# A change to a kernel

A Trainium2 kernel in raw Bass. Each change is traced through the code before it is run; then its result is given, and at the end why.

## The inputs

From the reference program:

~~~python
kernel_name = 'mk_metaformer_d2_conv_nhwc512_r4_d45907'
~~~

The reference program's inputs, by name, type and shape:

~~~text
x: float32 [8, 24, 24, 128]
L0_conv_wq_w: float32 [16, 128]
L0_conv_wq_b: float32 [16]
L0_conv_wk_w: float32 [16, 128]
L0_conv_wk_b: float32 [16]
L0_conv_wv_w: float32 [16, 128]
L0_conv_wv_b: float32 [16]
L0_conv_out_w: float32 [128, 16]
L0_conv_out_b: float32 [128]
L0_conv_w_bias_table: float32 [24, 24]
L0_ffn_router: float32 [128, 8]
L0_ffn_shared_gate: float32 [128, 64]
L0_ffn_shared_up: float32 [128, 64]
L0_ffn_shared_down: float32 [64, 128]
L0_ffn_W_gate: float32 [8, 128, 64]
L0_ffn_W_up: float32 [8, 128, 64]
L0_ffn_W_down: float32 [8, 64, 128]
L1_conv_Wq: float32 [128, 16]
L1_conv_Wk: float32 [128, 16]
L1_conv_Wv: float32 [128, 128]
L1_conv_gamma: float32 [1]
L1_ffn_switch_w: float32 [16, 128]
L1_ffn_switch_b: float32 [16]
L1_ffn_expert_w: float32 [16, 128, 128]
L1_ffn_expert_b: float32 [16, 128]
~~~

## The kernel

This version passes the check below. Parts that the changes do not touch are left out, as marked.

~~~python
from contextlib import ExitStack
import concourse.bass as bass
from concourse import mybir
F32 = mybir.dt.float32
F32R = mybir.dt.float32r
BF16 = mybir.dt.bfloat16
I32 = mybir.dt.int32
ALU = mybir.AluOpType
ACT = mybir.ActivationFunctionType
AX = mybir.AxisListType
B, S, C = 8, 24, 128
SS = S * S
N = B * SS
P = 128
NT = N // P
HID = 16
G96 = 4 * S
T96 = SS // G96
E2, H2 = 8, 64
NB2 = E2 // 2 + 1
# ... lines 21 to 24 left out
GT = 9
CH = 3 * P
HALF = SS // 2
NB_SS = -(-SS // P)
EPS_C, EPS_T = 1e-6, 1e-5
K_ID, K_TRI, K_ONE, K_DIAG, K_SEL, K_SGN, K_PRI, K_EB = 0, 128, 256, 384, 480, 992, 994, 1026
K_N = K_EB + 16
K_COLS = K_N + NT
class Steps:
    def __init__(self, eng, sem):
        self.eng, self.sem, self.base, self.n = eng, sem, 0, 0
    def did(self, ins):
        ins.then_inc(self.sem, 1)
        self.n += 1
    def wait(self):
        self.eng.wait_ge(self.sem, self.base + self.n)
# ... lines 41 to 46 left out
def metaformer_kernel(nc, A, out):
    ctx = ExitStack()
    with ctx:
        def sb(name, shape, dt=F32):
            return ctx.enter_context(nc.sbuf_tensor(name, shape, dt))
# ... lines 52 to 61 left out
        R = sb("R", [P, NT, C])
        konst = sb("konst", [P, K_COLS])
        ident = konst[:, K_ID:K_ID + P]
        xn = [sb(f"xn{p}", [P, GT, C]) for p in range(2)]
        NG = NT // GT
        st_all = sb("st", [P, NG, GT, 6])
        sm_all = sb("sm", [P, NG, 6, GT])
        rstd_all = sb("rstd", [P, NG, GT])
        st, sm, rstd = ([a[:, g] for g in range(NG)] for a in (st_all, sm_all, rstd_all))
        xTf = [sb(f"xTf{p}", [P, CH]) for p in range(2)]
# ... lines 72 to 78 stand in the diff
        slots = nc.dram_tensor("slots", [2 * SLOTS + N, C], F32, kind="Internal").ap()
        combine_w = nc.dram_tensor("combine_w", [E2, N], F32, kind="Internal").ap()
        def norm_stats(d, src, n, p, rows, eps, var_ok, mean=0.5):
            for t in range(n):
                ins = nc.vector.bn_stats(st[p][:rows, t, :], src[:, t, :])
            norm_moments(d, ins, n, p, rows, eps, var_ok, mean)
        def norm_moments(d, ins, n, p, rows, eps, var_ok, mean=0.5):
            moments(d, ins, st[p][:rows, 0:n, :], sm[p], n, rows, eps, var_ok, mean)
        def moments(d, ins, s, m, n, rows, eps, var_ok, mean):
            d.did(ins)
# ... lines 89 to 99 left out
            nc.vector.tensor_scalar(m[:rows, 5, :n], m[:rows, 3, :n], 1.0 / C, eps,
                                    ALU.mult, ALU.add).then_inc(var_ok, 1)
        NORM_STEPS = 7
        def norm_rstd(n, p, rows, rstd_ok):
            nc.gpsimd.tensor_tensor(rstd[p][:rows, :n], sm[p][:rows, 5, :n], neg_half[:rows, :n],
                                    ALU.pow).then_inc(rstd_ok, 1)
        def norm_apply(src, n, p, rows, xn_ok):
            for t in range(n):
                ins = nc.vector.tensor_scalar(xn[p][:rows, t, :], src[:, t, :], sm[p][:rows, 4, t:t + 1],
                                              rstd[p][:rows, t:t + 1], ALU.subtract, ALU.mult)
# ... lines 110 to 116 stand in the diff
        wstage = sb("wstage", [C, wcol + 2 * C])
        gu_w = [sb(f"gu_w{h}", [C, wcol + 2 * C], F32R) for h in range(2)]
        wd = sb("wd", [P, NB2, C])
# ... lines 120 to 122 left out
        gam = sb("gam", [P, 1])
        ew = sb("ew", [C, E1, C])
        eb = sb("eb", [P, E1, C])
# ... lines 126 to 132 stand in the diff
        local = ExitStack()
        ctx.callback(local.close)
        def lsb(name, shape, dt=F32):
            return local.enter_context(nc.sbuf_tensor(name, shape, dt))
        kvq = lsb("kvq", [G96, B, T96, 3 * HID])
        stage1 = ExitStack()
        ctx.callback(stage1.close)
        xall = stage1.enter_context(nc.sbuf_tensor("xall", [G96, B * T96, C], F32))
        NB1 = B * T96
        st1 = stage1.enter_context(nc.sbuf_tensor("st1", [G96, NB1, 6], F32))
# ... lines 143 to 157 left out
        ldt, ldk, ldo, ldr, lds = (sem(n) for n in "ldt ldk ldo ldr lds".split())
        with nc.Block() as block:
            @block.sync
            def _(sp):
                for b in range(B):
                    sp.dma_start(xall[:, T96 * b:T96 * (b + 1), :],
                                 A["x"][b].rearrange("(t r) w c -> (r w) t c", r=4)).then_inc(xa_in[b], 16)
                    if b == 0:
                        sp.dma_start(ident, A["konst"][:, K_ID:K_ID + P]).then_inc(ldi, 16)
                        sp.dma_start(wkvq[:], A["wkvq"]).then_inc(ldw, 16)
                    if b == 2:
                        sp.dma_start(bkvq[:], A["bkvq"].to_broadcast([G96, T96 * 3 * HID])).then_inc(ldb, 16)
                for k in range(4):
                    sp.dma_start(tabT[k * S:(k + 1) * S, :], A["tabT"]).then_inc(ldt, 16)
                sp.dma_start(konst[:, K_ID + P:], A["konst"][:, K_ID + P:]).then_inc(ldk, 16)
                sp.wait_ge(wo0, 1)
                sp.dma_start(wo[0:HID, :], A["woT"]).then_inc(ldo, 16)
                sp.dma_start(wo[32:33, :], A["ob"].rearrange("(o c) -> o c", o=1)).then_inc(ldo, 16)
                sp.dma_start(R[:], A["x"].rearrange("b h w c -> (b h w) c").rearrange(
                    "(t p) c -> p t c", p=P)).then_inc(ldr, 16)
                sp.dma_start(wstage[:], A["wstage"]).then_inc(lds, 16)
            @block.gpsimd
            def _(pool):
                nc.gpsimd.memset(wo[:], 0.0).then_inc(wo0, 1)
                nc.gpsimd.memset(neg_half[:], -0.5).then_inc(msk, 1)
                nc.gpsimd.memset(half1[:], -0.5).then_inc(msk, 1)
                nc.gpsimd.memset(ytok, 1.0).then_inc(msk, 1)
                pool.wait_ge(msk, 3)
                def add_bias(b):
                    pool.wait_ge(scl_ok, b + 1)
                    nc.gpsimd.tensor_tensor(kvq[:, b], scaled[b % 2][:].rearrange("p (t d) -> p t d", t=T96),
                                            bkvq[:].rearrange("p (t d) -> p t d", t=T96), ALU.add).then_inc(kvq_ok, 1)
# ... lines 190 to 201 left out
            def _(dve):
                d = Steps(dve, dve1)
                def variances(i):
                    for b in (2 * i, 2 * i + 1):
                        dve.wait_ge(xa_in[b], 16)
                        for t in range(T96 * b, T96 * (b + 1)):
                            ins = nc.vector.bn_stats(st1[:, t, :], xall[:, t, :])
# ... lines 209 to 221 left out
                def scale(b):
# ... lines 223 to 243 left out
            def _(pe):
# ... lines 245 to 268 left out
                nc.tensor.matmul(bank[7][:, :3 * HID], centre[:], wkvq[:], start=True, stop=True).then_inc(wc_ps, 1)
# ... lines 270 to 276 left out
            def _(act):
                def copy1(b):
# ... lines 279 to 281 left out
                    nc.scalar.activation(xaT[b % 2].rearrange("c (h n) -> c h n", h=2),
                                         psum[b % 2][:].rearrange("c (h n) -> c h n", h=2)[:, :, :HALF],
                                         ACT.Copy).then_inc(xaT_ok, 1)
                copy1(0)
                act.wait_ge(wc_ps, 1)
                nc.scalar.activation(wc[:], bank[7][:, :3 * HID], ACT.Copy).then_inc(wc_ok, 1)
# ... lines 288 to 298 left out
        mix_ps, qTs, y_ok, tok_ps, tok_ok = (sem(n) for n in "mix_ps qTs y_ok tok_ps tok_ok".split())
        y_in = sems("y_in")
        dve2 = sem("dve2")
        kv4 = kvq[:].rearrange("p b t (x d) -> p b t x d", x=3)
        split_h = sem("split_h")
        def btd(a):
# ... lines 305 to 310 stand in the diff
            @block.vector
            def _(dve):
# ... lines 313 to 315 left out
                for h in range(2):
                    nc.vector.tensor_tensor(half(ek, h), kv4[:, 4 * h:4 * h + 4, :, 0, :],
                                            kx[:].unsqueeze(1).to_broadcast([G96, 4, T96, HID]),
                                            ALU.subtract).then_inc(ksub, 1)
# ... lines 320 to 323 left out
                nc.vector.tensor_tensor(Wmix[:].rearrange("p (k i) -> p k i", k=4),
                                        konst[:G96, K_DIAG:K_DIAG + G96].rearrange("p (k i) -> p k i", k=4),
                                        tabT[:].unsqueeze(1).to_broadcast([G96, 4, S]), ALU.mult).then_inc(wmix, 1)
                for h in range(2):
                    dve.wait_ge(eks, h + 1)
                    nc.vector.tensor_tensor(half(ekv, h), half(ek, h), kv4[:, 4 * h:4 * h + 4, :, 1, :],
                                            ALU.mult).then_inc(ekvs, 1)
                for h in range(2):
# ... lines 332 to 337 left out
                    nc.vector.tensor_tensor(y[h], bank[3 * h + 1][:TD, :CH], m[:, 0], ALU.mult).then_inc(y_ok, 1)
            @block.scalar
            def _(act):
                act.wait_ge(ldt, 64)
                nc.scalar.activation(tabT[:], tabT[:], ACT.Exp).then_inc(tab, 1)
                nc.scalar.activation(btd(eq), kv4[:, :, :, 2, :], ACT.Exp, scale=-1.0).then_inc(eqs, 1)
                for h in range(2):
                    act.wait_ge(ksub, h + 1)
                    nc.scalar.activation(ek[:, 4 * h:4 * h + 4], ek[:, 4 * h:4 * h + 4], ACT.Exp).then_inc(eks, 1)
# ... lines 347 to 374 stand in the diff
                pe.wait_ge(dve2, 2)
                for h in range(2):
                    pe.wait_ge(ekvs, h + 1)
                    for b in range(4):
                        at = slice(b * G96, (b + 1) * G96)
                        nc.tensor.matmul(bank[3 * h][:TD, at], ek[:, 4 * h + b], Wmix[:], start=True, stop=True)
# ... lines 381 to 386 stand in the diff
        V = [sb(f"V{p}", [P, NB_SS, C + 1]) for p in range(2)]
        Q = [sb(f"Q{p}", [97, NB_SS * P], F32R) for p in range(3)]
# ... lines 389 to 401 left out
        xTH, xTL = wide1, wide2
        lm3, lg3 = sem("lm3"), sem("lg3")
        tr3, xt3, xl3 = (sem(n) for n in "tr3 xt3 xl3".split())
        dve3b, ex3, spl3, cps3, cH3, sl3 = (
            sem(n) for n in "dve3b ex3 spl3 cps3 cH3 sl3".split())
        wz3 = late_sem("wz3")
        cs, cin, cin0 = late_sems("cs", 3), late_sems("cin"), late_sem("cin_first")
# ... lines 409 to 415 stand in the diff
        CHUNKS = N // CH
        d8, ex8 = ([a[:, h * TH:(h + 1) * TH] for h in range(2)] for a in (
# ... lines 418 to 423 left out
        def first_max(d, v, oh, tmp, m):
            pri = konst[:, K_PRI:K_PRI + E2].unsqueeze(1).to_broadcast([P, TH, E2])
# ... lines 426 to 433 left out
        def choose(d, h, part):
            lg = lg2[:, h * TH:(h + 1) * TH, :]
            if part == 0:
                d.did(nc.vector.tensor_reduce(col[0][:], lg, AX.X, ALU.max))
                d.wait()
                nc.vector.tensor_tensor(d8[h], lg, wide(col[0]), ALU.subtract).then_inc(sl3, 1)
            elif part == 1:
                first_max(d, lg, w8[0], w8[2], col[0])
            elif part == 2:
                d.eng.wait_ge(sl3, h + 1)
# ... lines 444 to 450 left out
        def weigh(d, h):
            d.eng.wait_ge(ex3, h + 1)
# ... lines 453 to 457 left out
            nc.vector.tensor_tensor(weights[:, h * TH:(h + 1) * TH], w8[1][:], wide(col[1]),
                                    ALU.mult).then_inc(spl3, 1)
        cB = [pt_tiles[0][:, 0:E2 // 2, 0:CH], pt_tiles[1][:, 0:E2 // 2, P:P + CH]]
        def spread(sp, c, first=0, done=None):
            at = slice(CH * c, CH * (c + 1))
            by_half = combine_w[:, at].rearrange("(k two) n -> two k n", two=2)
            end = E2 // 2 if done is None else first + 1
            for half in range(2):
                sp.dma_start(cB[c % 2][H2 * half:H2 * (half + 1), first:end],
                             by_half[half:half + 1, first:end].to_broadcast([H2, end - first, CH])
                             ).then_inc(cin[c % 2] if done is None else done, 16)
        WB = (2, 3, 2, 3, 2) + EARLY * (4,)
        def store_weights(sp, first, end, done):
            at = slice(W_TILES[first][0] * P, W_TILES[end - 1][1] * P)
            sp.wait_ge(cH3, end)
            sp.dma_start(combine_w[:, at], cT[:, at]).then_inc(done, 16)
        def front_xT(n):
            return xTf[n % 2][:] if n < FRONT else sH[n % 2][:, :CH].bitcast(F32)
        def turn_bank(n):
            return bank[4 + n % 2 if n < FRONT else 4]
        def tiles3(n):
            return range(3 * n, 3 * n + 3)
# ... lines 480 to 488 stand in the diff
            nc.gpsimd.memset(zrow, 0.0).then_inc(z4, 1)
            pool.wait_ge(z4, 1)
            nc.gpsimd.memset(h4[0][H2:P], 0.0).then_inc(wz3, 1)
            pool.wait_ge(wz3, 2)
            rstd3(pool, 0)
# ... lines 494 to 499 stand in the diff
                                    bank[OUT_AT[n]][:, :CH].rearrange("p (t c) -> p t c", c=C),
                                    ALU.add).then_inc(tok_ok, 1)
        def stats3(dve, f, n):
            dve.wait_ge(tok_ok, n + 1)
# ... lines 504 to 510 stand in the diff
            nc.vector.tensor_tensor(xTL[:, at], turn_bank(n)[:, :CH], xTH[:, at].bitcast(F32),
                                    ALU.subtract).then_inc(xl3, 1)
        def keep_logits(dve, g):
# ... lines 514 to 526 stand in the diff
            for n in range(FRONT):
                residual3(dve, n)
                if n:
# ... lines 530 to 540 stand in the diff
            d = Steps(dve, dve3b)
# ... lines 542 to 564 stand in the diff
            if n >= 2:
                act.wait_ge(lm3, n - 1)
            nc.scalar.activation(front_xT(n), turn_bank(n)[:, :CH], ACT.Copy)
            nc.scalar.activation(xTH[:, CH * n:CH * (n + 1)], turn_bank(n)[:, :CH], ACT.Copy).then_inc(xt3, 1)
        def exponent3(act, h, at):
            act.wait_ge(sl3, h + 1)
# ... lines 571 to 576 stand in the diff
            normalised3(act, 2)
            for n in range(1, FRONT):
                copies3(act, n)
            exponent3(act, 0, 0)
        def weights_transposed(b):
            first, end = W_TILES[b]
            for t in range(first, end):
                last = nc.tensor.transpose(bank[WB[b]][:E2, (t - first) * P:(t - first + 1) * P], weights[:, t, :], ident)
            last.then_inc(cps3, 1)
        def project_out(pe, n):
            for t in range(3):
                last = nc.tensor.matmul(bank[OUT_AT[n]][:, t * P:(t + 1) * P],
                                        ytok[:, (3 * n + t) * P:(3 * n + t + 1) * P], wo[:],
# ... lines 590 to 599 stand in the diff
                pe.wait_ge(xl3, n)
            elif n >= 2:
                pe.wait_ge(xl3, n - 1)
            for t in tiles3(n):
                last = nc.tensor.transpose(turn_bank(n)[:, (t - 3 * n) * P:(t - 3 * n + 1) * P], xn[n // 3 % 2][:, t % GT, :], ident)
            last.then_inc(tr3, 1)
        def logits3(pe, n):
            pe.wait_ge(xt3, n + 1)
            if n >= FRONT:
                pe.wait_ge(xl3, n + 1)
# ... lines 610 to 614 left out
        def front_tensor(pe):
            pe.wait_ge(ldo, 32)
            for n in range(FRONT):
                if n in (0, CHUNKS // 2):
                    pe.wait_ge(y_in[n // (CHUNKS // 2)], 16 * T96)
# ... lines 620 to 637 stand in the diff
        y4 = [xTf[p][:] for p in range(2)]
        g_ps, u_ps, s_ok, t_ok, h_ok, dn, yS, zt, R_ok = (
            late_sem(n) for n in "g_ps u_ps s_ok t_ok h_ok dn yS zt R_ok".split())
# ... lines 641 to 646 left out
        hT, lT = wide1, wide2
# ... lines 648 to 657 left out
        def pair_unit(v):
            return v // (NB2 - 1) * NB2 + v % (NB2 - 1) + 1
# ... lines 660 to 664 left out
        JB = [(k * P, min(P, SS - k * P)) for k in range(NB_SS)]
        def energy_halves(u):
            return [j for j, (at, _) in enumerate(FIRST_E) if at == u]
# ... lines 668 to 681 stand in the diff
            sp.dma_start(K[q][0:64, :SS].bitcast(F32), sQK[n % 2][64:128, :].bitcast(F32)).then_inc(qk_in[n % 2], 16)
        def moe_gpsimd(pool):
                z = Steps(pool, k0)
# ... lines 685 to 692 left out
                for u in range(UNITS):
# ... lines 694 to 703 left out
                    nc.gpsimd.tensor_tensor(t4[v % 2], cB[c % 2][:, of_expert(u), :], s4[u % 2], ALU.mult).then_inc(t_ok, 1)
                    if u in RSTD3_AT:
                        rstd3(pool, RSTD3_AT[u])
                    elif u in RSTD_AT:
                        g = RSTD_AT.index(u)
                        pool.wait_ge(var5, g + 1)
                        norm_rstd(GT, g, P, rs5)
                    elif v > 8 and z.n < len(firsts) and u - 1 not in RSTD_AT:
                        ap, value = firsts[z.n]
                        pool.wait_ge(t_ok, v + 1)
                        z.did(nc.gpsimd.memset(ap.bitcast(F32), value))
                        z.wait()
# ... lines 716 to 721 stand in the diff
                sp.dma_start(ew[:], A["ew"]).then_inc(ld3, 16)
                sp.dma_start(eb[:], A["eb"].rearrange("(o e) c -> o e c", o=1).to_broadcast([P, E1, C])).then_inc(ld3, 16)
                sp.dma_start(ebr[:], A["eb"]).then_inc(ld3, 16)
# ... lines 725 to 728 left out
                store_weights(sp, 0, 1, cs[0])
                sp.wait_ge(cs[0], 16)
                spread(sp, 0, 0, cin0)
                spread(sp, 0, 1)
                store_weights(sp, 1, EARLY, cs[1])
                sp.wait_ge(cs[1], 16)
                spread(sp, 1)
# ... lines 736 to 744 stand in the diff
                        n = c - CHUNKS + 3
                        sp.wait_ge(k0, QK_FILLS)
                        sp.wait_ge(sth, 2 * (n + 1))
# ... lines 748 to 751 left out
        def moe_tensor(pe):
# ... lines 753 to 756 left out
                def feed(u):
# ... lines 758 to 764 left out
                    if not shared(u):
# ... lines 766 to 768 left out
                        else:
                            pe.wait_ge(cH3, EARLY)
                        product3(bank[2 + v % 2][:, :CH], slice((2 * k + 1) * P, (2 * k + 2) * P), tokens).then_inc(u_ps, 1)
                def down(u):
                    c, k = divmod(u, NB2)
# ... lines 774 to 781 stand in the diff
                    pe.wait_ge(xn5, 1)
                    if c:
                        pe.wait_ge(t_lo, c)
                    else:
                        pe.wait_ge(cH3, len(W_TILES))
                    for t in range(3):
                        last = nc.tensor.transpose(bank[4][:, t * P:(t + 1) * P], xn[0][:, 3 * c + t, :], ident)
                    last.then_inc(t_ps, 1)
                def first_qk(n, h):
# ... lines 791 to 798 left out
                    nc.tensor.matmul(o, gu_w[1][:, w], hT[:, at], start=False, stop=True).then_inc(qkh, 1)
                def first_energy(j):
# ... lines 801 to 807 left out
                    if b == 7:
                        pe.wait_ge(R_ok, u // NB2 - 1)
# ... lines 810 to 816 left out
                def back(c):
# ... lines 818 to 820 left out
                    else:
                        pe.wait_ge(tok_ok, CHUNKS)
                    if c < CHUNKS - 1 and halves_in(7, NB2 * (c + 1) + LAG + 1):
                        pe.wait_ge(eh_mx, halves_in(7, NB2 * (c + 1) + LAG + 1))
# ... lines 825 to 829 left out
                pe.wait_ge(tok_ok, 4)
                for u in range(UNITS + LAG):
# ... lines 832 to 835 left out
                    c, k = divmod(u - LAG - 1, NB2)
                    if k == 0 and c >= 1:
                        back(c - 1)
                    if u == 0:
                        pe.wait_ge(spl3, 1)
                        for b in range(EARLY):
# ... lines 842 to 857 stand in the diff
                        pe.wait_ge(spl3, 2)
                        pe.wait_ge(xl3, CHUNKS)
                        if b > EARLY:
                            pe.wait_ge(cH3, b)
                        weights_transposed(b)
                    if u in FIRST_T:
                        first_transposes(FIRST_T.index(u))
                    if u in FIRST_QK:
                        first_qk(*divmod(FIRST_QK.index(u), 2))
# ... lines 867 to 871 left out
        def moe_scalar(act):
                def silu(u):
                    act.wait_ge(g_ps, u + 1)
                    if u >= 2:
                        if shared(u - 2):
                            act.wait_ge(h_ok, u - 1)
                        else:
                            act.wait_ge(t_ok, pair(u - 2) + 1)
                    r = rows(u)
                    nc.scalar.activation(s4[u % 2][:r], bank[u % 2][:r, :CH], ACT.Silu).then_inc(s_ok, 1)
                def channels(c):
                    act.wait_ge(dn, NB2 * (c + 1))
                    if c >= 2:
                        act.wait_ge(zt, c - 1)
                    nc.scalar.activation(y4[c % 2], bank[5 + c % 2][:, :CH], ACT.Copy).then_inc(yS, 1)
                weights_copy(act, 0)
                silu(0)
                for b in range(1, EARLY):
                    weights_copy(act, b)
# ... lines 891 to 904 stand in the diff
                        c = FIRST_T.index(u)
                        act.wait_ge(t_ps, c + 1)
                        act.wait_ge(g_ps, 3 * NB2)
                        nc.scalar.activation(hT[:, c * CH:(c + 1) * CH], bank[4][:, :CH], ACT.Copy).then_inc(t_hi, 1)
                    if u in FIRST_QK:
                        j = FIRST_QK.index(u)
                        act.wait_ge(qkh, j + 1)
                        nc.scalar.activation(sH[j // 2][:, j % 2 * HALF:(j % 2 + 1) * HALF], bank[4][:, :HALF], ACT.Copy,
                                             scale=konst[:, K_SGN:K_SGN + 1]).then_inc(shh, 1)
                    if u == UNITS + 1:
                        act.wait_ge(mT, 1)
                        nc.scalar.activation(K[0][64:65, :SS], psum[1][0:1, :SS], ACT.Copy).then_inc(mH, 1)
# ... lines 917 to 919 left out
        def moe_vector(dve, d3, f3):
                def hidden(u):
                    if u >= 3:
                        dve.wait_ge(dn, u - 2)
                    if shared(u):
                        dve.wait_ge(s_ok, u + 1)
                        nc.vector.tensor_tensor(h4[u % 3][:H2], bank[u % 2][H2:P, :CH], s4[u % 2][:H2], ALU.mult).then_inc(h_ok, 1)
                    else:
                        dve.wait_ge(u_ps, pair(u) + 1)
                        dve.wait_ge(t_ok, pair(u) + 1)
                        nc.vector.tensor_tensor(h4[u % 3], bank[2 + pair(u) % 2][:, :CH], t4[pair(u) % 2],
                                                ALU.mult).then_inc(h_ok, 1)
# ... lines 932 to 936 left out
                def stats(g, part):
                    if part == 0:
                        dve.wait_ge(R_ok, 3 * (g + 1))
                    for t in range(3 * part, 3 * part + 3):
                        ins = nc.vector.bn_stats(st[g][:, t, :], R[:, GT * g + t, :])
                    if part == 2:
                        norm_moments(f, ins, GT, g, P, EPS_C, var5)
                def normalised(g, part):
                    if part == 0:
                        dve.wait_ge(rs5, g + 1)
                    for t in range(3 * part, 3 * part + 3):
                        ins = nc.vector.tensor_scalar(xn[g][:, t, :], R[:, GT * g + t, :], sm[g][:, 4, t:t + 1],
                                                      rstd[g][:, t:t + 1], ALU.subtract, ALU.mult)
                    if part == 2:
                        ins.then_inc(xn5, 1)
                def first_low(c):
                    dve.wait_ge(t_hi, c + 1)
                    at = slice(c * CH, (c + 1) * CH)
                    nc.vector.tensor_tensor(lT[:, at], bank[4][:, :CH], hT[:, at].bitcast(F32), ALU.subtract).then_inc(t_lo, 1)
                def first_stack(n, h):
                    dve.wait_ge(shh, 2 * n + h + 1)
                    at = slice(h * HALF, (h + 1) * HALF)
                    nc.vector.scalar_tensor_tensor(sQK[n][:, at], bank[4][:, :HALF], konst[:, K_SGN + 1:K_SGN + 2],
                                                   sH[n][:, at].bitcast(F32), ALU.mult, ALU.subtract).then_inc(sth, 1)
# ... lines 961 to 971 left out
                                            ALU.max).then_inc(mx0, 1)
                f = Steps(dve, dve5)
# ... lines 974 to 984 stand in the diff
                        if CHOOSE_AT[u] == 0:
                            dve.wait_ge(lg3, NG)
                        choose(d3, 1, CHOOSE_AT[u])
                    if u == WEIGH_AT:
                        weigh(d3, 1)
                    c, k = divmod(u - LAG - 2, NB2)
# ... lines 991 to 1005 left out
                    if u == UNITS - 7:
                        nc.vector.tensor_copy(tri[:], konst[:, K_TRI:K_TRI + P]).then_inc(k6, 1)
                        nc.vector.tensor_copy(ones[:], konst[:, K_ONE:K_ONE + P]).then_inc(k6, 1)
# ... lines 1009 to 1085 left out
        def i_blocks(n):
            g, odd = n // 2, n % 2
# ... lines 1088 to 1117 left out
        with nc.Block() as block:
            @block.gpsimd
            def _(pool):
                front_gpsimd(pool)
                moe_gpsimd(pool)
                for g in range(BEFORE, NG):
# ... lines 1124 to 1129 left out
                    for t in range(GT):
                        ins = nc.gpsimd.tensor_scalar(xn[p][:, t, :], R[:, GT * g + t, :], sm[p][:, 4, t:t + 1],
# ... lines 1132 to 1169 left out
            def _(sp):
# ... lines 1171 to 1202 left out
            def _(dve):
# ... lines 1204 to 1224 left out
                def attended(n, ks):
                    blocks = i_blocks(n)
                    dve.wait_ge(pv, NB_SS * n + ks[-1] + 1)
                    for k in ks:
                        _, m, _, lo = blocks[k]
# ... lines 1230 to 1233 left out
                    for k in ks:
                        _, m, tile, lo = blocks[k]
# ... lines 1236 to 1341 left out
                f3 = Steps(dve, dve3)
# ... lines 1343 to 1346 left out
                for n in range(B):
                    stats = n + 2 if n in (0, 1) else behind(n, 3)
                    for k in range(NB_SS):
# ... lines 1350 to 1355 left out
                        if stats is not None and k < 3:
# ... lines 1357 to 1362 left out
                            for t in range(3 * k, 3 * k + 3):
                                to = st[stats % 2][:, t, :] if stats < 2 or n < 2 else stT[:, t, :]
                                ins = nc.vector.bn_stats(to, R[:, GT * stats + t, :])
# ... lines 1366 to 1394 left out
                def stats_tail(first, end):
                    for t in range(first, end):
                        ins = nc.vector.bn_stats(stT[:, t - FIRST2, :], R[:, t, :])
# ... lines 1398 to 1421 left out
                def combine(part):
                    dve.wait_ge(ga8[part], 16 * 3)
                    for t in range(3 * part, 3 * part + 3):
                        ins = nc.vector.scalar_tensor_tensor(R[:, t, :], fetched[t // GT][:, t % GT, :], prob[:, t:t + 1],
# ... lines 1426 to 1454 left out
                def add_expert_bias(first, end, b, done, last=True):
                    dve.wait_ge(b9, done)
                    dve.wait_ge(s9, count)
                    ins = nc.vector.tensor_tensor(R[:, first:end, :], R[:, first:end, :],
# ... lines 1459 to 1497 left out
            def _(act):
# ... lines 1499 to 1516 left out
                for n in range(B):
                    g = behind(n, 4)
                    for k in range(NB_SS):
# ... lines 1520 to 1542 left out
                        if g is not None and k < 3:
# ... lines 1544 to 1546 left out
                            for t in range(3 * k, 3 * k + 3):
                                ins = nc.scalar.activation(xn_buffer(g)[:, t, :], R[:, GT * g + t, :], ACT.Identity,
                                                           bias=nmr[g % 2][:, t:t + 1], scale=rstd[g % 2][:, t:t + 1])
                            ins.then_inc(xn6, 1)
                        if k == 3 and 0 <= n < B:
# ... lines 1552 to 1554 left out
                            for kk, (_, m) in enumerate(JB):
                                at = kk // 4 * 512 + kk % 4 * C
                                ins = nc.scalar.activation(V[n % 2][:m, kk, :C], psum[2][:m, at:at + C], ACT.Copy,
                                                           scale=gam[:m])
# ... lines 1559 to 1568 left out
                def normalise_tail(c):
                    first, end = TAIL[c]
                    for t in range(first, end):
                        i = t - FIRST2
                        ins = nc.scalar.activation(tail_xn(t), R[:, t, :], ACT.Identity, bias=nmrT[:, i:i + 1],
                                                   scale=rstdT[:, i:i + 1])
# ... lines 1575 to 1618 left out
            def _(pe):
# ... lines 1620 to 1934 left out
~~~

## The check

Each version is built for the chip and then run in the instruction-level simulator with its race detector on. The run must end, and the outputs must be finite and agree with the reference within bounds. A version can fail by a data race, a semaphore race, a deadlock, NaN or inf, wrong values, a read of memory that it has not written, or a refusal by the build. The simulator fills memory that was never written with NaN and refuses most reads of bytes that still belong to an earlier tile. The race detector takes semaphore waits and drains, with what follows from them, as order. Queue order serves between TensorE's matmuls and transposes, except in the row-tile case below; on another engine it does not order a compute instruction's write after an earlier compute instruction's read, whatever the distance. It also counts as data races, when nothing orders them, two engines on one PSUM bank and 32-partition quadrant, reads included; two matmuls from different row tiles of one tiling mode into one bank and quadrant; and two Pool instructions in which different Q7 cores both read or both write the same 16 partitions, the cores being counted from each operand's start partition. A wait on an engine's compute instruction covers its earlier compute instructions. Most reads of SBUF or PSUM bytes last written under another tensor's name are refused, padding included.

## Change 1, to the kernel above

~~~diff
--- before.py
+++ after.py
@@ -72,7 +72,7 @@
         wide0 = sb("wide0", [P, 2 * NB_SS * NB_SS * P])
         wide1 = sb("wide1", [P, N], F32R)
         wide2 = sb("wide2", [P, N], F32R)
-        ytok = wide2[0:33, :].bitcast(F32)
+        ytok = wide2[:].bitcast(F32)
         neg_half = sb("neg_half", [P, 13])
         psum = [ctx.enter_context(nc.psum_tensor(f"ps{j}", [P, 1024], F32)) for j in range(4)]
         bank = [psum[j // 2][:, (j % 2) * 512:(j % 2) * 512 + 512] for j in range(8)]
@@ -110,7 +110,7 @@
             ins.then_inc(xn_ok, 1)
         wkvq = sb("wkvq", [C, 3 * HID])
         bkvq = sb("bkvq", [G96, T96 * 3 * HID])
-        wo = sb("wo", [33, C])
+        wo = sb("wo", [P, C])
         tabT = sb("tabT", [G96, S])
         Wmix = sb("Wmix", [G96, G96])
         wcol = 2 * NB2 * P - P
@@ -126,7 +126,7 @@
         ebr = sb("ebr", [E1, C])
         NXE = 9
         xe_all = sb("xe_all", [P, NXE * CH])
-        nmr3 = [sb(f"nmr3_{g}", [P, GT]) for g in range(NG)]
+        nmr3 = sb("nmr3", [P, GT])
         W_QK, W_V = wcol, wcol + C
         ld = sem("ld")
         ld2 = sem("ld2")
@@ -305,6 +305,13 @@
             return a[:].rearrange("p b (t d) -> p b t d", t=T96)
         def half(a, h):
             return a[:, 4 * h:4 * h + 4].rearrange("p b (t d) -> p b t d", t=T96)
+        def lay_out_y(eng, h, odd):
+            eng.wait_ge(y_ok, h + 1)
+            for t in range(odd, T96, 2):
+                to = ytok[0:HID, :].rearrange("d (b t n) -> d b t n", b=B, t=T96)
+                eng.dma_start(to[:, 4 * h:4 * h + 4, t, :],
+                              y[h][t * HID:(t + 1) * HID, :].rearrange("d (b n) -> d b n", b=4)
+                              ).then_inc(y_in[h], 16)
         var3, rs3, dve3, nm3 = (sem(n) for n in "var3 rs3 dve3 nm3".split())
         xna, xnd, ld3 = sem("xna"), sem("xnd"), late_sem("ld3")
         with nc.Block() as block:
@@ -347,28 +354,15 @@
                 for h in range(2):
                     act.wait_ge(mix_ps, h + 1)
                     nc.scalar.activation(mt[:, 2 * h], bank[3 * h + 2][:TD, :CH], ACT.Copy).then_inc(qTs, 1)
-                for h in range(2):
-                    act.wait_ge(y_ok, h + 1)
-                    for t in range(1, T96, 2):
-                        to = ytok[0:HID, :].rearrange("d (b t n) -> d b t n", b=B, t=T96)
-                        act.dma_start(to[:, 4 * h:4 * h + 4, t, :],
-                                      y[h][t * HID:(t + 1) * HID, :].rearrange("d (b n) -> d b n", b=4)
-                                      ).then_inc(y_in[h], 16)
-                    if h == 0:
-                        act.wait_ge(lds, 16)
-                        nc.scalar.activation(gu_w[0][:], wstage[:], ACT.Copy).then_inc(split_h, 1)
+                lay_out_y(act, 0, 1)
+                act.wait_ge(lds, 16)
+                nc.scalar.activation(gu_w[0][:], wstage[:], ACT.Copy).then_inc(split_h, 1)
             @block.sync
             def _(sp):
                 sp.dma_start(wd[:, 0:NB2 - 1, :], A["wd"].rearrange("(k p) c -> p k c", p=P)).then_inc(ld2, 16)
                 sp.dma_start(wd[0:H2, NB2 - 1, :], A["wd_s"]).then_inc(ld2, 16)
                 sp.dma_start(rt2[:], A["rt2"]).then_inc(ld2, 16)
-                for h in range(2):
-                    sp.wait_ge(y_ok, h + 1)
-                    for t in range(0, T96, 2):
-                        to = ytok[0:HID, :].rearrange("d (b t n) -> d b t n", b=B, t=T96)
-                        sp.dma_start(to[:, 4 * h:4 * h + 4, t, :],
-                                     y[h][t * HID:(t + 1) * HID, :].rearrange("d (b n) -> d b n", b=4)
-                                     ).then_inc(y_in[h], 16)
+                lay_out_y(sp, 0, 0)
             @block.tensor
             def _(pe):
                 pe.wait_ge(wmix, 1)
@@ -381,6 +375,8 @@
                         nc.tensor.matmul(bank[3 * h + 1][:TD, at], ekv[:, 4 * h + b], Wmix[:], start=True, stop=True)
                         last = nc.tensor.transpose(bank[3 * h + 2][:TD, at], eq[:, 4 * h + b], ident[:G96, :G96])
                     last.then_inc(mix_ps, 1)
+                for _ in range(6):
+                    nc.tensor.matmul(bank[6], ident, konst[:, :512], start=True, stop=True)
         local.close()
         BEFORE = 2
         var5, rs5, xn5, dve5, k0 = (late_sem(n) for n in "var5 rs5 xn5 dve5 k0".split())
@@ -409,7 +405,7 @@
         cT = lsb("cT", [E2, N])
         TH = NT // 2
         FRONT = TH // 3
-        OUT_AT = (6, 7, 0, 1, 6, 7, 6, 7, 4, 5, 6, 7)
+        OUT_AT = (6, 7, 0, 1, 6, 7, 6, 7, 1, 7, 6, 7)
         LOGIT_AT = [bank[2][:, :GT * E2], bank[3][:, :GT * E2]] + 2 * [bank[4][:, CH:CH + GT * E2]]
         W_TILES = [(h * TH + t, h * TH + min(t + 4, TH)) for h in range(2) for t in range(0, TH, 4)]
         EARLY = len(W_TILES) // 2
@@ -480,9 +476,9 @@
         def rstd3(pool, g):
             pool.wait_ge(var3, g + 1)
             norm_rstd(GT, g, P, rs3)
-            if g != 1:
+            if g == 0:
                 pool.wait_ge(rs3, g + 1)
-                nc.gpsimd.tensor_tensor(nmr3[g][:], sm[g][:, 4, :], rstd[g][:], ALU.mult).then_inc(nm3, 1)
+                nc.gpsimd.tensor_tensor(nmr3[:], sm[g][:, 4, :], rstd[g][:], ALU.mult).then_inc(nm3, 1)
         def front_gpsimd(pool):
             nc.gpsimd.memset(wd[H2:P, NB2 - 1, :], 0.0).then_inc(wz3, 1)
             pool.wait_ge(wz3, 1)
@@ -494,6 +490,7 @@
             rstd3(pool, 1)
             for h in range(2):
                 pool.wait_ge(y_in[h], 16 * T96)
+            rstd3(pool, 2)
         def residual3(dve, n):
             dve.wait_ge(tok_ps, n + 1)
             nc.vector.tensor_tensor(R[:, 3 * n:3 * n + 3, :], R[:, 3 * n:3 * n + 3, :],
@@ -504,7 +501,7 @@
             for t in tiles3(n):
                 ins = nc.vector.bn_stats(st[t // GT][:, t % GT, :], R[:, t, :])
             if n % 3 == 2:
-                norm_moments(f, ins, GT, n // 3, P, EPS_T, var3, mean=0.5 if n // 3 == 1 else -0.5)
+                norm_moments(f, ins, GT, n // 3, P, EPS_T, var3, mean=-0.5 if n < 3 else 0.5)
         def low_halves3(dve, n):
             dve.wait_ge(xt3, n + 1)
             at = slice(CH * n, CH * (n + 1))
@@ -514,13 +511,17 @@
             dve.wait_ge(lm3, 3 * (g + 1))
             nc.vector.tensor_copy(lg2[:, GT * g:GT * (g + 1), :],
                                   LOGIT_AT[g].rearrange("p (t e) -> p t e", e=E2)).then_inc(lg3, 1)
+        def apply(dve, n):
+            g = n // 3
+            dve.wait_ge(rs3, g + 1)
+            if g >= 2:
+                dve.wait_ge(tr3, 3 * (g - 1))
+            for t in tiles3(n):
+                i = t % GT
+                ins = nc.vector.tensor_scalar(xn[g % 2][:, i, :], R[:, t, :], sm[g][:, 4, i:i + 1],
+                                              rstd[g][:, i:i + 1], ALU.subtract, ALU.mult)
+            ins.then_inc(xnd, 1)
         def front_vector(dve, f):
-            def apply(n):
-                dve.wait_ge(rs3, 2)
-                for t in tiles3(n):
-                    ins = nc.vector.tensor_scalar(xn[1][:, t - GT, :], R[:, t, :], sm[1][:, 4, t - GT:t - GT + 1],
-                                                  rstd[1][:, t - GT:t - GT + 1], ALU.subtract, ALU.mult)
-                ins.then_inc(xnd, 1)
             dve.wait_ge(split_h, 1)
             nc.vector.tensor_tensor(gu_w[1][:], wstage[:], gu_w[0][:].bitcast(F32), ALU.subtract).then_inc(wlo, 1)
             dve.wait_ge(ldr, 16)
@@ -530,11 +531,17 @@
                     stats3(dve, f, n - 1)
             stats3(dve, f, FRONT - 1)
             low_halves3(dve, 0)
+            residual3(dve, 6)
             low_halves3(dve, 1)
+            stats3(dve, f, 6)
             for n in range(3, FRONT):
-                apply(n)
-            for n in range(2, FRONT):
-                low_halves3(dve, n)
+                apply(dve, n)
+            low_halves3(dve, 2)
+            residual3(dve, 7)
+            low_halves3(dve, 3)
+            stats3(dve, f, 7)
+            low_halves3(dve, 4)
+            low_halves3(dve, 5)
             keep_logits(dve, 0)
             keep_logits(dve, 1)
             dve.wait_ge(lg3, 2)
@@ -542,23 +549,19 @@
             for part in range(4):
                 choose(d, 0, part)
             weigh(d, 0)
-            for n in range(FRONT, FRONT + 3):
-                residual3(dve, n)
-                stats3(dve, f, n)
+            residual3(dve, 8)
+            stats3(dve, f, 8)
+            apply(dve, 6)
             return d
         def weights_copy(act, b):
             first, end = W_TILES[b]
             act.wait_ge(cps3, b + 1)
             nc.scalar.activation(cT[:, first * P:end * P], bank[WB[b]][:E2, :(end - first) * P], ACT.Copy).then_inc(cH3, 1)
         def normalised3(act, n):
-            g = n // 3
-            act.wait_ge(nm3, 1 if g == 0 else g)
-            if g >= 2:
-                act.wait_ge(tr3, 3 * (g - 1))
+            act.wait_ge(nm3, 1)
             for t in tiles3(n):
-                i = t % GT
-                ins = nc.scalar.activation(xn[g % 2][:, i, :], R[:, t, :], ACT.Identity,
-                                           bias=nmr3[g][:, i:i + 1], scale=rstd[g][:, i:i + 1])
+                ins = nc.scalar.activation(xn[0][:, t, :], R[:, t, :], ACT.Identity,
+                                           bias=nmr3[:, t:t + 1], scale=rstd[0][:, t:t + 1])
             ins.then_inc(xna, 1)
         def copies3(act, n):
             act.wait_ge(tr3, n + 1)
@@ -571,6 +574,7 @@
             nc.scalar.activation(ex8[h], d8[h], ACT.Exp).then_inc(ex3, 1)
             nc.scalar.activation(once[0:1, at:at + 1], konst[0:1, K_ID:K_ID + 1], ACT.Silu)
         def front_scalar(act):
+            lay_out_y(act, 1, 1)
             normalised3(act, 0)
             normalised3(act, 1)
             copies3(act, 0)
@@ -590,10 +594,10 @@
                                         start=True, stop=True)
             last.then_inc(tok_ps, 1)
         def turned3(pe, n):
-            if n // 3 == 1:
+            if n < 3:
+                pe.wait_ge(xna, n + 1)
+            else:
                 pe.wait_ge(xnd, n - 2)
-            else:
-                pe.wait_ge(xna, n + 1 if n < 3 else n - 2)
             if n == 9:
                 pe.wait_ge(lg3, 3)
             if n >= FRONT:
@@ -620,18 +624,19 @@
                 if n >= 4:
                     pe.wait_ge(tok_ok, n - 3)
                 project_out(pe, n)
+            pe.wait_ge(y_in[1], 16 * T96)
+            for n in (6, 7, 8):
+                pe.wait_ge(tok_ok, n - 1 if n < 8 else 4)
+                project_out(pe, n)
             pe.wait_ge(ld2, 16 * LOADS2)
+            pe.wait_ge(split_h, 1)
             for n in range(FRONT):
                 turned3(pe, n)
                 if n:
                     logits3(pe, n - 1)
+                for _ in range(2):
+                    nc.tensor.matmul(bank[0][:, :CH], gu_w[0][:, :P], gu_w[0][:, :CH], start=True, stop=True)
             logits3(pe, FRONT - 1)
-            pe.wait_ge(y_in[1], 16 * T96)
-            pe.wait_ge(tok_ok, FRONT)
-            project_out(pe, 6)
-            project_out(pe, 7)
-            pe.wait_ge(xl3, FRONT - 1)
-            project_out(pe, 8)
         s4 = [wstage[:, q * CH:(q + 1) * CH] for q in range(2)]
         t4 = [xe_all[:, q * CH:(q + 1) * CH] for q in range(2)]
         h4 = [xe_all[:, (2 + q) * CH:(3 + q) * CH] for q in range(3)]
@@ -668,14 +673,18 @@
         def halves_in(b, u):
             return max((j + 1 for j, (at, b_) in enumerate(FIRST_E) if b_ == b and at < u), default=0)
         FILLS, QK_FILLS = 27, 15
-        LATE_W = (19, 20, 21, 22, 23)
-        TURN_AT = {5: 6, 6: 7, 7: 8, 10: 9, 11: 10, 12: 11}
-        LOGITS_AT = {u + 1: n for u, n in TURN_AT.items()}
-        NORMAL_AT = {u - 1: n for u, n in TURN_AT.items()}
-        RSTD3_AT = {2: 2, 7: 3}
-        KEEP_AT = {9: 2, 14: 3}
-        CHOOSE_AT = {14: 0, 15: 1, 16: 2, 17: 3}
-        EXP_AT, WEIGH_AT = 15, 18
+        LATE_W = (22, 23, 24, 25, 26)
+        TURN_AT = {2: 6, 4: 7, 6: 8, 11: 9, 13: 10, 15: 11}
+        LOGITS_AT = {u + 2: n for u, n in TURN_AT.items()}
+        COPY_AT = {u - 1: n for u, n in TURN_AT.items()}
+        LOW_AT = {u - 2: n for u, n in TURN_AT.items()}
+        OUT_STEPS = {1: (9, 10), 4: (11,)}
+        RESIDUAL_AT = {1: 9, 3: 10, 5: 11}
+        NORMAL_AT = {0: 7, 2: 8, 8: 9, 10: 10, 12: 11}
+        RSTD3_AT = {7: 3}
+        KEEP_AT = {8: 2, 16: 3}
+        CHOOSE_AT = {16: 0, 17: 1, 18: 2, 19: 3}
+        EXP_AT, WEIGH_AT = 17, 20
         def rows_to(sp, n):
             q = n % 3
             sp.dma_start(Q[q][0:64, :SS].bitcast(F32), sQK[n % 2][0:64, :].bitcast(F32)).then_inc(qk_in[n % 2], 16)
@@ -716,6 +725,7 @@
                 assert z.n == len(firsts) == FILLS
                 z.wait()
         def moe_sync(sp):
+                lay_out_y(sp, 1, 0)
                 sp.dma_start(rt1[:], A["rt1"]).then_inc(ld3, 16)
                 sp.dma_start(rb1[:], A["rb1"].rearrange("(o e) -> o e", o=1).to_broadcast([P, E1])).then_inc(ld3, 16)
                 sp.dma_start(gam[:], A["gam"].rearrange("(o e) -> o e", o=1).to_broadcast([P, 1])).then_inc(ld3, 16)
@@ -736,9 +746,13 @@
                 for c in range(2, CHUNKS // 2):
                     sp.wait_ge(t_ok, (NB2 - 1) * (c - 1))
                     spread(sp, c)
-                store_weights(sp, EARLY, len(W_TILES), cs[2])
+                store_weights(sp, EARLY, EARLY + 1, cs[2])
                 sp.wait_ge(cs[2], 16)
-                for c in range(CHUNKS // 2, CHUNKS):
+                sp.wait_ge(t_ok, (NB2 - 1) * (CHUNKS // 2 - 1))
+                spread(sp, CHUNKS // 2)
+                store_weights(sp, EARLY + 1, len(W_TILES), cs[2])
+                sp.wait_ge(cs[2], 32)
+                for c in range(CHUNKS // 2 + 1, CHUNKS):
                     sp.wait_ge(t_ok, (NB2 - 1) * (c - 1))
                     spread(sp, c)
                     if c in (CHUNKS - 3, CHUNKS - 2):
@@ -774,8 +788,8 @@
                     o, q = bank[5 + c % 2][:, :CH], u % 3
                     if k == 0 and c >= 2:
                         pe.wait_ge(yS, c - 1)
-                    if k == 0 and c < 2:
-                        pe.wait_ge(tok_ok, 10 + c)
+                    if k == 0 and c == 1:
+                        pe.wait_ge(tok_ok, 11)
                     pe.wait_ge(h_ok, u + 1)
                     nc.tensor.matmul(o, wd[:, of_expert(u), :], h4[q], start=k == 0, stop=k == NB2 - 1).then_inc(dn, 1)
                 def first_transposes(c):
@@ -842,16 +856,14 @@
                             if b >= 2:
                                 pe.wait_ge(cH3, b - 1)
                             weights_transposed(b)
-                        pe.wait_ge(xl3, FRONT)
-                        project_out(pe, 9)
-                        for n in (10, 11):
-                            pe.wait_ge(tok_ok, n - 3)
-                            project_out(pe, n)
+                        pe.wait_ge(tok_ok, 9)
+                    for n in OUT_STEPS.get(u, ()):
+                        if n == 11:
+                            pe.wait_ge(tok_ok, 10)
+                        project_out(pe, n)
                     if u in LOGITS_AT:
                         logits3(pe, LOGITS_AT[u])
                     if u in TURN_AT:
-                        if TURN_AT[u] == FRONT:
-                            pe.wait_ge(tok_ok, 9)
                         turned3(pe, TURN_AT[u])
                     if u in LATE_W:
                         b = EARLY + LATE_W.index(u)
@@ -891,14 +903,12 @@
                 for u in range(UNITS + LAG + 1):
                     if u + 1 < UNITS:
                         silu(u + 1)
-                    if u in NORMAL_AT:
-                        normalised3(act, NORMAL_AT[u])
-                    if u in TURN_AT:
-                        copies3(act, TURN_AT[u])
+                    if u in COPY_AT:
+                        copies3(act, COPY_AT[u])
                     if u == EXP_AT:
                         exponent3(act, 1, 0)
-                    if u in LATE_W:
-                        weights_copy(act, EARLY + LATE_W.index(u))
+                    if u + 1 in LATE_W:
+                        weights_copy(act, EARLY + LATE_W.index(u + 1))
                     if u + 1 == UNITS:
                         nc.scalar.activation(once[0:1, 1:2], konst[0:1, K_ID:K_ID + 1], ACT.Exp)
                     if u in FIRST_T:
@@ -974,11 +984,13 @@
                 for u in range(UNITS + 1):
                     if u < UNITS:
                         hidden(u)
-                    if u in (0, 1, 2):
-                        residual3(dve, 9 + u)
-                        stats3(dve, f3, 9 + u)
-                    if u in TURN_AT:
-                        low_halves3(dve, TURN_AT[u])
+                    if u in LOW_AT:
+                        low_halves3(dve, LOW_AT[u])
+                    if u in NORMAL_AT:
+                        apply(dve, NORMAL_AT[u])
+                    if u in RESIDUAL_AT:
+                        residual3(dve, RESIDUAL_AT[u])
+                        stats3(dve, f3, RESIDUAL_AT[u])
                     if u in KEEP_AT:
                         keep_logits(dve, KEEP_AT[u])
                     if u in CHOOSE_AT:
~~~

### Trace

1. Hunks in order:
- `ytok` widens from 33 to 128 partitions of `wide2`, and `wo` becomes `[P, C]`.
- `nmr3` shrinks to one tensor.
- `lay_out_y` holds the y DMAs. Half 0 stays in the first block; half 1 moves to `front_scalar` and `moe_sync`.
- Six matmuls are added on bank 6. `OUT_AT[8]` goes 4→1 and `OUT_AT[9]` 5→7.
- `rstd3` writes `nmr3` only for g 0, and `rstd3(pool, 2)` moves into `front_gpsimd`.
- The mean sign in `stats3` changes. `apply` moves to DVE for all chunks from 3 up, and `normalised3` keeps only chunks 0 to 2.
- Front order changes on DVE and PE. Two matmuls per turn are added on bank 0.
- The `TURN_AT`, `LOGITS_AT`, `COPY_AT`, `LOW_AT` and related tables are new or changed.
- The late weights move, with an extra store of one piece on `cs[2]`. The `down` wait changes.

2. Wider contraction. The Pool memsets `wo[:]` to 0 on all 128 partitions before `wo0`; DMAs fill rows 0:16 and row 32. `ytok` is 1.0 everywhere, then rows 0:16 take y. Rows 33 to 127 add 1.0 × 0 = 0. Every byte is written under the names `wo` and `wide2`. The reservation for `wo` does not grow, since the bytes are per partition. `xTL` is also `wide2`: does `low_halves3(n)` overwrite columns still to be projected? It waits on `xt3`, which follows `tr3`, which follows `project_out(n)` on PE. Chunks 9 to 11 project at u=1, 1, 4 and turn at 11, 13, 15, so the order holds.

3. Late y DMAs. `y_ok` reaches 2 in the first block, so neither wait blocks. `y_in[1]` gets three DMAs from ACT and three from SP, 16 × 6, matching `16 * T96`. The allocation of `y` is left out; if it belongs to `local`, its bytes may be reused after `local.close()`. PE now executes `pe.wait_ge(y_in[1], 16 * T96)` before any `turned3`, so the logits, routing and weight writes that hang on it come after those reads. The Pool waits on `y_in` at the same place as before, and R, st, sm, xn and rstd come from names allocated ahead of `local`. No printed early write reaches y.

4. Warm-up matmuls. Bank 6 is not among banks 0 to 5 of the mix, and 512 fp32 columns fill one bank exactly. `konst[:, :512]` includes the `K_DIAG` columns that DVE reads before `wmix`; its wait for `ldk` is in left-out lines, and `wmix` carries it to PE. The bank 0 matmuls read `gu_w[0]` after `pe.wait_ge(split_h, 1)`. Bank 0's earlier reader is residual 2, and PE has waited `tok_ok` ≥ 6 for chunk 7.

5. Projection banks. Chunk 6 on bank 6 waits `tok_ok` 5 (residual 4). Chunk 7 on bank 7 waits 6 (residual 5). Chunk 8 on bank 1 waits 4 (residual 3). Chunks 9 and 10 follow `tok_ok` 9, and chunk 11 on bank 7 waits 10, which is residual 9. `down` with c=1 on bank 6 waits 11, residual 10. With c=0, bank 5 was last read by `low_halves3(5)`; DVE's `weigh` follows that, and PE waits `spl3` ≥ 1. For bank 1, the feed of unit 1 must follow residual 8; the wait for `tok_ok` 9 stands at u=0. The call of `feed` is left out.

6. Normalisation. Group 0 gets mean factor −0.5 and ACT's bias form; groups 1 to 3 get 0.5 and subtract. Both signs fit. `xnd` counts 3, 4, 5, ... so `turned3(n)` waiting n−2 is exact. `apply(6)` waits `rs3` 3 and `tr3` 3 before rewriting xn[0]; `apply(9)` waits `rs3` 4 and `tr3` 6. The Pool's `rstd3(2)` needs `stats3(8)` on DVE, which needs `project_out(8)` from PE and routing from PE and ACT; none of this needs `rstd3(2)`. No circle.

7. Front order. `residual3(6)` needs `tok_ps` 7, issued before any turn. Turn 3 waits `xnd` 1 and `xl3` 2; DVE does low 0, low 1, then apply 3. Low 2 needs turn 2, which waits only `xna` 3 and `xl3` 1. The sequence drains.

8. Lookahead in the main loop. DVE at u=0 does low 6, which waits for ACT's copy at u=1 and PE's turn at u=2. PE there needs unit 2's feed, whose bank 0 depends on hidden(0), already done. At DVE u=2, low 7 awaits PE u=4: the feed of unit 4 needs hidden(2), done; chunk 11 needs `tok_ok` 10, given at u=1; `logits3(6)` needs `xl3` 7, given at u=0. At DVE u=13, low 11 awaits PE u=15, with apply 11 done at 12 and low 10 at 11. `KEEP_AT` 16 awaits logits 11 at PE u=17.

9. Could `down` or `back` stand in the way? `down(u-LAG)` needs its hidden product, so a two-step lookahead wants LAG of at least 2. ACT's copy 10 at u=12 awaits PE u=13; if `back(1)` fell there and `channels(1)` followed that copy, the two would block each other. The value of LAG, the waits of `back` and the call of `channels` are left out. This remains the open risk; no printed line makes it a circle.

10. Bank 4 holds turns and logits. `logits3(6)` waits `xl3` 7, so both readers of turn 6 are past; copy 7 waits `tr3` 8, after those logits on PE. The Trainium skill's PSUM page calls two engines on one bank and quadrant a collision, and here waits separate them. Turn 9 waits `lg3` 3. The late weights wait `spl3` 2 and `xl3` 12.

11. Late weights. Piece 5 covers tiles 18 to 21; chunk 6 needs 18 to 20. `cs[2]` is waited at 16 before the second store, then at 32. `spread(6)` waits `t_ok` 20, which ends chunk 4 on the same buffer. ACT copies at 21 to 25 follow PE's 22 to 26 after a silu whose feed precedes. Whether `FIRST_T` lies past 26 is not printed.

12. Weighing: the printed lines show no race, stale read or wrong count. The riskiest new access is the late DMA read of y[1], closed by PE's early wait on `y_in[1]`. The tight loop schedule leaves a deadlock as the likeliest failure. The forecast is a pass.

Verdict before the run: it passes the check (chance of passing: 68 in 100).

### Result

The version passed the check.

## Why change 1 passed

A near version failed with a data race:

~~~text
RaceCondition: Single-core race (core 0)
READ(wide2) without proper synchronization with prior op WRITE(wide2) that updates y_in1 to 16, but this READ only waited on y_in1 >= 0. The prior op is SDMA packets on HWDGE queue of SP (qSPDynamicHW) engines 0,1,2,3,4,5,6,7,8,9,10,11,12,13,14,15 (#26 on engine 0).
Prior Instruction I-1027 :  SP DMACopy wait:S[y_ok]>=2 out=[dt.float32@wide2_set+2304:[[4608, 16], [576, 4], [1, 96]]] in=[dt.float32@xe_all_set+384:[[3456, 16], [96, 4], [1, 96]]] queue=qSPDynamicHW mode=Copy oob_is_err=True cce_op=AluOpType.bypass single_packet=False ant_dge_precooked=False  update:S[y_in1]+=16
[cut]
~~~

From that version to this one:

~~~diff
--- before.py
+++ after.py
@@ -625,4 +625,5 @@
                     pe.wait_ge(tok_ok, n - 3)
                 project_out(pe, n)
+            pe.wait_ge(y_in[1], 16 * T96)
             for n in (6, 7, 8):
                 pe.wait_ge(tok_ok, n - 1 if n < 8 else 4)
~~~

The change projects chunks 6 to 8 before any turn and moves the half-1 layout DMAs out of the block that computes `y`, into `front_scalar` and `moe_sync`. Those chunks read `ytok`, a view of `wide2`, from column 6 × 384 = 2304. That is where `lay_out_y` puts half 1.

In the front loop n runs only 0 to 5, so `if n in (0, CHUNKS // 2)` waits only for `y_in[0]`. The later `pe.wait_ge(y_in[1], 16 * T96)` makes PE wait for 96, all six DMAs. Three come from ACT and three from SP, 16 each. Before the change the same wait stood ahead of `project_out(pe, 6)`.

The near version differs only in lacking that line. Its message reports a READ of `wide2` that "only waited on y_in1 >= 0" against an SP DMACopy writing `wide2_set+2304`. The reader is not named; it is likely the first matmul of `project_out(pe, 6)`. The other waits there, on `tok_ok`, free PSUM banks and say nothing of the SP and ACT DMAs.

The deciding rule comes from the message and from the Trainium skill's DMA page: data has landed only at the full completion count, so a reader must be ordered after it, as by its own wait or through another engine's. The near version was not run on a chip, where PE could multiply the 1.0 fill or a partly written y.

The trace in hindsight. The forecast was right. Step 3 had the deciding wait and its count of six DMAs, but set it ahead of the turns and what hangs on them, not against the reads of `ytok` in `project_out` of chunks 6 to 8. Step 12 named the right line but gave its hazard as "the late DMA read of y[1]"; the run without the line reports the read of `wide2` racing the DMA's write. The recounts of banks, `tok_ok`, `xl3` and `t_ok` 20 hold. Steps 1 and 3 call the block of the y DMAs the first, but it is the second `nc.Block()` printed; their conclusions do not depend on it.

Steps 3, 4, 5, 9 and 11 left points to unprinted lines. The message settles step 3's doubt on allocation: y[1] lies in `xe_all`, at column 384, so not in `local`. The pass settles in the simulator step 9's fear of a circle.

To carry over. When a consumer or the DMAs that feed it are moved, check that the consumer is still ordered after the full count on each half's own semaphore before its first read, by its own wait or through another engine's. A wait placed in a loop counts only for the indices that the loop reaches.
